# A change to a kernel

A Trainium2 kernel in Tile for eight cores. Each change is traced through the code before it is run; then its result is given, and at the end why.

## The inputs

From the reference program:

~~~python
kernel_name = 'mk_flamingo_gated_d1_seqx_r4_073d47'
~~~

The reference program's inputs, by name, type and shape, before any split over the cores:

~~~text
x: bfloat16 [32, 128, 256]
ctx_1024: bfloat16 [32, 128, 256]
g_xattn: bfloat16 [1]
g_ffn: bfloat16 [1]
L0_xattn_igate_w: bfloat16 [8, 768]
L0_xattn_igate_b: bfloat16 [8]
L0_xattn_fgate_w: bfloat16 [8, 768]
L0_xattn_fgate_b: bfloat16 [8]
L0_xattn_ln_scale: bfloat16 [256]
L0_ffn_wg: bfloat16 [256, 8]
L0_ffn_w1: bfloat16 [8, 256, 1024]
L0_ffn_b1: bfloat16 [8, 1024]
L0_ffn_w2: bfloat16 [8, 1024, 256]
L0_ffn_b2: bfloat16 [8, 256]
~~~

## The kernel

This version passes the check below. Parts that the changes do not touch are left out, as marked.

~~~python
import numpy as np
from concourse import mybir
import concourse.bass as bass
F32 = mybir.dt.float32
BF16 = mybir.dt.bfloat16
U32 = mybir.dt.uint32
I32 = mybir.dt.int32
ALU = mybir.AluOpType
ACT = mybir.ActivationFunctionType
AX = mybir.AxisListType
ET = mybir.EngineType
NB = 4
S = 128
D = 256
NH = 8
DH = 32
E = 8
H = 1024
HC = 8
C = 96
# ... lines 21 to 28 left out
def kernel(tc, ins, outs):
    nc = tc.nc
    x, ctx = ins["x"], ins["ctx_1024"]
    out = outs[0]
    w1, b1, w2, b2 = ins["L0_ffn_w1"], ins["L0_ffn_b1"], ins["L0_ffn_w2"], ins["L0_ffn_b2"]
    wg = ins["L0_ffn_wg"]
    with (
        tc.sbuf_pool(name="const", bufs=1) as cp,
        tc.sbuf_pool(name="work", bufs=2) as wp,
        tc.psum_pool(name="psum", bufs=8) as pp,
        tc.manual_schedule(engines={ET.PE, ET.Activation, ET.DVE, ET.Pool, ET.SP}),
    ):
# ... lines 41 to 67 stand in the diff
            b = cp.tile([128, HC, D], BF16, name=f"w2_{e}")
            nc.sync.dma_start(out=a[:], in_=w1[e].rearrange("(c p) h -> p c h", p=128))
            nc.sync.dma_start(out=b[:], in_=w2[e].rearrange("(c p) d -> p c d", p=128))
            w1_sb.append(a)
            w2_sb.append(b)
        def warm(n, cols=512):
            wt = one([128, 512], F32, "wt")
            for _ in range(n):
                nc.tensor.matmul(wt[:, 0:cols], lhsT=ones_b[:], rhs=ones_w[:, 0:cols], start=True, stop=True)
        ident = cp.tile([128, 128], BF16, name="ident")
        ident_f = cp.tile([128, 128], F32, name="ident_f")
        ones_b = cp.tile([128, 128], BF16, name="ones_b")
# ... lines 80 to 82 left out
        wpad = cp.tile([128, 7, NB, 64], BF16, name="wpad")
        a_st = cp.tile([128, 128], BF16, name="a_st")
        m_st = cp.tile([128, 128], BF16, name="m_st")
        zeros_f = cp.tile([32, 128], F32, name="zeros_f")
        mean_b = cp.tile([128, 128], BF16, name="mean_b")
        eps5 = cp.tile([128, 1], F32, name="eps5")
# ... lines 89 to 96 stand in the diff
        nc.vector.memset(wpad[:], 0.0)
        nc.vector.memset(eps5[:], 1e-5)
        nc.vector.memset(lnq[:], float(-0.5 * np.log(DH)))
        nc.vector.memset(brow[:], 0.0)
        nc.gpsimd.affine_select(out=ident[:], in_=ident[:], compare_op=ALU.not_equal, fill=1.0,
                                base=0, pattern=[[-1, 128]], channel_multiplier=1)
        nc.gpsimd.tensor_copy(ident_f[:], ident[:])
        nc.gpsimd.affine_select(out=maskT[:], in_=maskT[:], compare_op=ALU.is_ge, fill=MASKED,
                                base=0, pattern=[[1, 128]], channel_multiplier=-1)
        nc.gpsimd.memset(a_st[:], 0.0)
        nc.gpsimd.memset(m_st[:], 0.0)
        nc.gpsimd.memset(zeros_f[:], 0.0)
        sel = cp.tile([128, 32], BF16, name="sel")
        nc.gpsimd.tensor_add(sel[:], ident[:, 0:32], ident[:, 32:64])
        nsel = cp.tile([128, 32], BF16, name="nsel")
        nc.gpsimd.tensor_scalar_mul(nsel[:], sel[:], -1.0)
# ... lines 113 to 119 stand in the diff
        kT = [cp.tile([128, 2, 2, S], BF16, name=f"kT{g}") for g in range(2)]
# ... lines 121 to 147 stand in the diff
            brow[0:1, :].rearrange("p (k b h) -> p k b h", k=2, b=NB),
# ... lines 149 to 171 stand in the diff
                for n, c in enumerate((2, 3, 4, 5)):
# ... lines 173 to 178 stand in the diff
                pair = [one([128, 4, S], F32, "qk") for _ in range(2)]
                tiles += pair
                for i in range(2):
                    for c in range(2):
                        for j2 in range(2):
                            r0 = 32 * (2 * jj + j2)
                            o = pair[j2][:, 2 * i + c, :]
                            nc.tensor.matmul(o, lhsT=kT[g][r0:r0 + 32, c, i, :], rhs=xT[g][r0:r0 + 32, c, i, :],
                                             start=True, stop=False)
                            nc.tensor.matmul(o, lhsT=kT[g][r0:r0 + 32, c, i, :], rhs=nmu[g][r0:r0 + 32, i, :],
                                             start=False, stop=True)
                yield tiles
# ... lines 191 to 234 stand in the diff
        lt_tab = cp.tile([128, 8, 8], F32, name="lt_tab")
        nc.gpsimd.affine_select(out=ustrict[:], in_=ones_b[:], compare_op=ALU.is_gt, fill=0.0,
                                base=0, pattern=[[1, 128]], channel_multiplier=-1)
        nc.gpsimd.iota(iota1[:], pattern=[[1, C]], base=1, channel_multiplier=0,
                       allow_small_or_imprecise_dtypes=True)
        nc.gpsimd.iota(iota8[:], pattern=[[1, E]], base=0, channel_multiplier=0,
                       allow_small_or_imprecise_dtypes=True)
        nc.gpsimd.memset(mhalf[:], -0.5)
# ... lines 243 to 269 stand in the diff
            L = one([128, 4, S], F32, "L")
            nc.tensor.matmul(L[:], lhsT=ident[:], rhs=maskT[:].unsqueeze(1).to_broadcast([128, 4, S]),
# ... lines 272 to 287 stand in the diff
        x2 = cp.tile([128, NB, D], F32, name="x2")
        x2n = cp.tile([128, NB, D], BF16, name="x2n")
        m12 = cp.tile([128, NB, 3, E], BF16, name="m12")
        gk = cp.tile([128, NB, 2], F32, name="gk")
        posm = cp.tile([128, NB, E], BF16, name="posm")
        pos = cp.tile([128, NB, 2, E], F32, name="pos")
        P = [cp.tile([128, 2, E, C], BF16, name=f"P{g}") for g in range(2)]
        xg = [cp.tile([128, 2, E, C], BF16, name=f"xg{g}") for g in range(2)]
        def rstd_pool(mv, name):
            ve = wp.tile([128, 2], F32, name=name + "_ve")
            nc.gpsimd.tensor_scalar_add(ve[:], mv[:, :, 1], 1e-5)
            r = wp.tile([128, 2], F32, name=name)
            nc.gpsimd.tensor_tensor(out=r[:], in0=ve[:], in1=mhalf[:], op=ALU.pow)
            return r
        def rstd_act(mv, name):
            ve = wp.tile([128, 2], F32, name=name + "_ve")
            nc.scalar.activation(ve[:], mv[:, :, 1], ACT.Ln, bias=eps5[:])
            r = wp.tile([128, 2], F32, name=name)
            nc.scalar.activation(r[:], ve[:], ACT.Exp, scale=-0.5)
            return r
        def weigh(g, qks, cT):
            for j in range(4):
                nc.vector.tensor_tensor(out=cT[:, :, j].rearrange("p b c s -> p b (c s)"),
                                        in0=qks[j][:].rearrange("p (b c) s -> p b (c s)", b=2),
                                        in1=dT[g][:, :, j].rearrange("p b c s -> p b (c s)"), op=ALU.mult)
        def weigh_batch(g, i, qks, cT):
            for j in range(4):
                nc.vector.tensor_tensor(out=cT[:, i, j], in0=qks[j][:, 2 * i:2 * i + 2, :], in1=dT[g][:, i, j],
                                        op=ALU.mult)
        def value(g, i, cT):
            hv = one([128, NH, DH + 1], F32, "hv")
            for h in range(NH):
                nc.tensor.matmul(hv[:, h, :], lhsT=cT[:, i, h % 4, h // 4, :], rhs=vaug[:, 2 * g + i, h, :],
                                 start=(h == 0), stop=(h == 7))
            return hv
        def values(g, cT):
            hvs = []
            nr = wp.tile([128, 2, NH, 1], F32, name="nr")
            for i in range(2):
                hvs.append(value(g, i, cT))
                nc.vector.tensor_copy(nr[:, i, :, 0], hvs[i][:, :, DH])
            nc.vector.scalar_tensor_tensor(out=nr[:], in0=nr[:], scalar=-1.0, in1=nr[:], op0=ALU.mult, op1=ALU.max)
            return hvs, nr
        def normalize(g, hvs, nr):
            nc.vector.scalar_tensor_tensor(out=nr[:, :, :, 0], in0=nr[:, :, :, 0], scalar=1e-6,
                                           in1=en[:, 2 * g:2 * g + 2, :], op0=ALU.add, op1=ALU.max)
            nc.vector.reciprocal(nr[:], nr[:])
            hn = wp.tile([128, 2, NH, DH], F32, name="hn")
            for i in range(2):
                nc.vector.tensor_tensor(out=hn[:, i], in0=hvs[i][:, :, 0:DH],
                                        in1=nr[:, i].to_broadcast([128, NH, DH]), op=ALU.mult)
            return hn[:].rearrange("p b h d -> p b (h d)")
        def stats(src, name):
            mv = wp.tile([128, 2, 2], F32, name=name)
            sts = []
            for i in range(2):
                st = wp.tile([128, 6], F32, name=name + "_st")
                nc.vector.bn_stats(st[:], src(i))
                sts.append(st)
            for i in range(2):
                nc.vector.bn_aggr(mv[:, i, :], sts[i][:])
            return mv
        def scaled(hnf, mv):
            t = wp.tile([128, 2, D], F32, name="t")
            for i in range(2):
                nc.vector.scalar_tensor_tensor(out=t[:, i, :], in0=hnf[:, i, :], scalar=mv[:, i, 0:1], in1=lnsg[:],
                                               op0=ALU.subtract, op1=ALU.mult)
            return t
        def residual(g, t, r):
            for i in range(2):
                nc.vector.scalar_tensor_tensor(out=x2[:, 2 * g + i, :], in0=t[:, i, :], scalar=r[:, i:i + 1],
# ... lines 359 to 368 stand in the diff
            x2T = wp.tile([128, 2, 2, 2, 128], BF16, name="x2T")
            for n in range(2):
                xT_ps = one([128, 2, 2, 128], BF16, "xT_ps")
# ... lines 372 to 382 stand in the diff
                for n, (a, b) in enumerate(((0, 0), (0, 1), (1, 0))):
                    for c in range(2):
                        nc.tensor.matmul(lg[:, i, :], lhsT=x2T[:, a, i, c, :], rhs=wgh[:, b, c, :],
                                         start=(n == 0 and c == 0), stop=(n == 2 and c == 1))
            return lg
        def choose(g, lg):
            top = wp.tile([128, 2, 8], F32, name="top")
            idx = wp.tile([128, 2, 8], U32, name="idx")
            for i in range(2):
# ... lines 392 to 419 stand in the diff
            nc.tensor.matmul(pr[:], lhsT=ustrict[:], rhs=mg, start=True, stop=False)
            nc.tensor.matmul(pr[:, 1], lhsT=ones_b[:], rhs=mg[:, 0], start=False, stop=(g == 0))
            if g == 1:
                for n in range(2):
                    nc.tensor.matmul(pr[:, :, 0:2, :], lhsT=ones_b[:],
                                     rhs=m12[:, n:n + 1, 0:2, :].to_broadcast([128, 2, 2, E]),
                                     start=False, stop=(n == 1))
            nc.vector.scalar_tensor_tensor(out=posm[:, 2 * g:2 * g + 2, :], in0=pr[:, :, 2, :], scalar=1.0,
                                           in1=mg[:, :, 2, :], op0=ALU.add, op1=ALU.mult)
# ... lines 429 to 441 stand in the diff
            nc.gpsimd.tensor_tensor(out=dl[:], in0=dl[:], in1=r3[:], op=ALU.mult)
            th = wp.tile([128, 2], F32, name="th")
            nc.scalar.activation(th[:], dl[:], ACT.Tanh, scale=0.5)
# ... lines 445 to 526 stand in the diff
        hTs = {}
        def up(g, e):
            hT = wp.tile([128, HC, C], BF16, tag="hT", name="hT")
            hTs[(g, e)] = hT
            for hf in range(2):
                hps = one([128, 4, C], F32, "hps")
                for k in range(4):
                    hc = hf * 4 + k
                    for c in range(2):
                        nc.tensor.matmul(hps[:, k, :], lhsT=w1_sb[e][:, c, hc * 128:(hc + 1) * 128],
                                         rhs=xg[g][:, c, e, :], start=(c == 0), stop=(c == 1))
                if hf == 1 and (g == 1 or e in (0, 6, 7)):
                    hb = wp.tile([128, 4, C], F32, name="hb")
                    nc.vector.tensor_tensor(
                        out=hb[:], in0=hps[:],
                        in1=b1T[:, e * HC + 4:e * HC + 8].unsqueeze(2).to_broadcast([128, 4, C]), op=ALU.add)
                    nc.scalar.activation(hT[:, 4:8, :], hb[:], ACT.Gelu)
                else:
                    for k in range(4):
                        hc = hf * 4 + k
                        nc.scalar.activation(hT[:, hc, :], hps[:, k, :], ACT.Gelu,
                                             bias=b1T[:, e * HC + hc:e * HC + hc + 1])
        def down(g, e, halves=(0, 1)):
            hT = hTs[(g, e)]
            yp = one([128, len(halves), C], F32, "yp")
            for n, f in enumerate(halves):
# ... lines 553 to 556 left out
            nc.vector.tensor_tensor(out=yT[g][:, h0:h0 + n, e * C:(e + 1) * C], in0=yp[:],
                                    in1=b1T[:, 64 + 2 * e + h0:64 + 2 * e + h0 + n].unsqueeze(2).to_broadcast([128, n, C]),
                                    op=ALU.add)
        def back(g, ks):
            yb = one([128, len(ks), 2, 128], BF16, "yb")
            for n, k in enumerate(ks):
                for f in range(2):
                    nc.tensor.transpose(yb[:, n, f, :], yT[g][:, f, k * 128:(k + 1) * 128], ident[:])
# ... lines 565 to 567 left out
        def leftovers():
            flag = nc.values_load(over[0:1, 0:1], engines=[ET.PE, ET.Activation, ET.DVE, ET.SP, ET.Pool],
                                  min_val=0, max_val=1, skip_runtime_bounds_check_because="the flag is the result of a comparison")
            bank = one([128, 512], F32, "acc")
            accs[0] = bank[:].rearrange("p (i d) -> p i d", i=2)
            with tc.If(flag != 0, preferred_fallthrough_block=False):
                go = cp.tile([128, NB, E], F32, name="go")
                for g in range(2):
                    nc.vector.scalar_tensor_tensor(out=go[:, 2 * g:2 * g + 2], in0=posm[:, 2 * g:2 * g + 2, :],
                                                   scalar=float(C), in1=Gs[g][:], op0=ALU.is_gt, op1=ALU.mult)
                xo = cp.tile([128, 2, NB, 128], BF16, tag="big2", name="xo")
                for c in range(2):
                    for b in range(NB):
                        nc.tensor.matmul(bank[:, b * 128:(b + 1) * 128], lhsT=x2n[:, b, c * 128:(c + 1) * 128],
                                         rhs=ident[:], start=True, stop=True)
                    nc.vector.tensor_copy(xo[:, c], bank[:].rearrange("p (b s) -> p b s", b=NB))
                w1o = cp.tile([128, 2, H], BF16, tag="big3", name="w1o")
                w2o = cp.tile([128, HC, D], BF16, tag="big4", name="w2o")
                b1o = cp.tile([128, HC], F32, name="b1o")
                b2o = cp.tile([128, D], BF16, name="b2o")
                g1o = cp.tile([128, NB, 1], F32, name="g1o")
                ho = [cp.tile([128, 4, NB, 128], BF16, tag=f"big{n}", name=f"ho{n}") for n in range(2)]
                with tc.For_i(0, E, 1) as e:
                    nc.sync.dma_start(out=w1o[:], in_=w1[bass.ds(e, 1)].rearrange("o (c p) h -> p (o c) h", p=128))
                    nc.sync.dma_start(out=w2o[:], in_=w2[bass.ds(e, 1)].rearrange("o (c p) d -> p (o c) d", p=128))
                    nc.vector.tensor_copy(b1o[:], b1T[:, bass.ds(e * HC, HC)])
                    nc.sync.dma_start(out=b2o[:], in_=b2[bass.ds(e, 1)].rearrange("o d -> (o d)").partition_broadcast(128))
                    nc.vector.tensor_copy(g1o[:], go[:, :, bass.ds(e, 1)])
                    for hc in range(HC):
                        ho_ps = bank[:].rearrange("p (b s) -> p b s", b=NB)
# ... lines 598 to 610 left out
        def counts():
# ... lines 612 to 626 left out
            with tc.collective(replica_groups=GROUPS, shared_outs=[cnt_all[:]], sems=1) as cc:
                (recv,) = cc.sems
                inc = cc.remote_dma_broadcast_einops(cnt_all[:], cnt[:], remote_sem=recv, repeat="R p f -> S p R f")
# ... lines 630 to 644 left out
        def gates(g, off):
            kp = wp.tile([128, 2, 2, E], F32, name="kp")
            nc.gpsimd.tensor_tensor(out=kp[:], in0=pos[:, 2 * g:2 * g + 2],
                                    in1=off[:, 0:1, :].rearrange("p o (k e) -> p o k e", k=2).to_broadcast([128, 2, 2, E]),
                                    op=ALU.add)
            nc.gpsimd.tensor_scalar(kp[:], kp[:], CAP, None, ALU.is_lt)
            nc.gpsimd.tensor_tensor(out=kp[:], in0=kp[:], in1=m12[:, 2 * g:2 * g + 2, 0:2, :], op=ALU.mult)
            nc.gpsimd.tensor_tensor(out=kp[:], in0=kp[:],
                                    in1=gk[:, 2 * g:2 * g + 2, :].unsqueeze(3).to_broadcast([128, 2, 2, E]),
                                    op=ALU.mult)
            nc.gpsimd.tensor_tensor(out=Gs[g][:], in0=kp[:, :, 0, :], in1=kp[:, :, 1, :], op=ALU.add)
        def gated(g, i):
            if True:
                nc.vector.tensor_tensor(out=Gp[g][:, i], in0=P[g][:, i],
                                        in1=Gs[g][:, i, :].unsqueeze(2).to_broadcast([128, E, C]), op=ALU.mult)
        def turn(g):
            for i in range(2):
                pT_ps = one([128, K6, 128], BF16, "pT_ps")
                for k in range(K6):
                    nc.tensor.transpose(pT_ps[:, k, :],
                                        Gp[g][:, i].rearrange("p e c -> p (e c)")[:, k * 128:(k + 1) * 128], ident[:])
                nc.vector.tensor_copy(pgT[g][:, i], pT_ps[:])
                yield
        fin = [cp.tile([128, 2, D], BF16, name=f"fin{g}") for g in range(2)]
        fin_all = [cp.tile([128, 8, 2, D], BF16, name=f"fin_all{g}") for g in range(2)]
        def combine(g, k):
            if k == 0 and g == 1:
                accs[1] = one([128, 2, D], F32, "acc")[:]
# ... lines 673 to 675 left out
        def finish_group(g, pieces):
            fa_ = fin_all[g]
            w = 2 // pieces
            with tc.collective(replica_groups=GROUPS, shared_outs=[fa_[:]], sems=pieces) as cc:
                incs = []
                for n in range(pieces):
                    sl = slice(n * w, (n + 1) * w)
                    nc.vector.tensor_tensor(out=fin[g][:, sl], in0=accs[g][:, sl], in1=x2[:, 2 * g + n * w:2 * g + (n + 1) * w, :],
                                            op=ALU.add)
                    incs.append(cc.remote_dma_broadcast_einops(
                        fa_[:, :, sl].rearrange("p r i d -> p r (i d)"), fin[g][:, sl].rearrange("p i d -> p (i d)"),
                        remote_sem=cc.sems[n], repeat="R p f -> S p R f"))
                for n in range(pieces):
                    sl = slice(n * w, (n + 1) * w)
                    cc.wait_inc(cc.sems[n], incs[n], acquire=[fa_[:, :, sl]])
                    for i in range(n * w, (n + 1) * w):
                        nc.sync.dma_start(out=out[:, :, :].rearrange("(r b) s d -> b s r d", b=NB)[2 * g + i],
                                          in_=fa_[:, :, i, :])
        offs = []
        def side():
            weigh(1, qks1, cT[1])
            yield
            yield
            yield
            hv1, nr1 = values(1, cT[1])
            hnf = normalize(1, hv1, nr1)
            yield
            mv = stats(lambda i: hnf[:, i, :], "mv2")
            r = rstd_pool(mv, "r2")
            yield
            t = scaled(hnf, mv)
            residual(1, t, r)
            yield
            high(2)
            high(3)
            yield
            low(2)
            low(3)
            yield
            yield
            x2T = x2_turn(1)
            mv3 = stats(lambda i: x2[:, 2 + i, :], "mv3")
            r3 = rstd_pool(mv3, "r3")
            yield
            lg = logits(1, x2T)
            top = choose(1, lg)
# ... lines 722 to 749 stand in the diff
                back(0, (2, 3))
            next(s1, None)
            down(0, e)
            next(s1, None)
        up(1, 0)
# ... lines 755 to 757 left out
        for e in range(E):
# ... lines 759 to 766 left out
            if e == 3:
                next(t0)
                next(t0)
# ... lines 770 to 774 left out
            if e == 5:
                next(t1)
                next(t1)
# ... lines 778 to 793 left out
~~~

## The check

Each version is built for the chip and then run in the instruction-level simulator with its race detector on. The run must end, and the outputs must be finite and agree with the reference within bounds. A version can fail by a data race, a semaphore race, a deadlock, NaN or inf, wrong values, a read of memory that it has not written, or a refusal by the build. The simulator fills memory that was never written with NaN and refuses most reads of bytes that still belong to an earlier tile. Tile gives a tile its slot at its first write; tiles of one tag take their slots in the order in which the code first writes them, while other ready work may be reordered; a deadlock over slots is found when the kernel is built.

## Change 1, to the kernel above

~~~diff
--- before.py
+++ after.py
@@ -41,27 +41,28 @@
         def one(shape, dtype, name):
             return pp.tile(shape, dtype, tag="bank", name=name)
         x_sb = [cp.tile([128, 2, D], BF16, name=f"x_sb{g}") for g in range(2)]
-        c_sb = [cp.tile([128, 2, D], BF16, name=f"c_sb{g}") for g in range(2)]
+        c_all = cp.tile([128, NB, D], BF16, name="c_all")
+        c_sb = [c_all[:, 2 * g:2 * g + 2] for g in range(2)]
         gw_nat = cp.tile([16, 3 * D], BF16, name="gw_nat")
         gb_nat = cp.tile([1, 2, NH], BF16, name="gb_nat")
-        for g in range(2):
-            nc.sync.dma_start(out=x_sb[g][:], in_=x[2 * g:2 * g + 2].rearrange("b s d -> s b d"))
-            nc.scalar.dma_start(out=c_sb[g][:], in_=ctx[2 * g:2 * g + 2].rearrange("b s d -> s b d"))
-        nc.sync.dma_start(out=gw_nat[0:8, :], in_=ins["L0_xattn_igate_w"][:, :])
-        nc.sync.dma_start(out=gw_nat[8:16, :], in_=ins["L0_xattn_fgate_w"][:, :])
-        nc.scalar.preload_act_table_set("natural_log_exp_and_others")
         lns_b = cp.tile([128, D], BF16, name="lns_b")
         g_b = cp.tile([128, 2], BF16, name="g_b")
         wg_sb = cp.tile([128, 2, E], BF16, name="wg_sb")
         b12_nat = cp.tile([80, 128], BF16, name="b12_nat")
+        nc.sync.dma_start(out=x_sb[0][:], in_=x[0:2].rearrange("b s d -> s b d"))
+        nc.scalar.dma_start(out=c_all[:], in_=ctx[:, :, :].rearrange("b s d -> s b d"))
+        nc.sync.dma_start(out=x_sb[1][:], in_=x[2:4].rearrange("b s d -> s b d"))
+        nc.scalar.dma_start(out=gw_nat[0:8, :], in_=ins["L0_xattn_igate_w"][:, :])
+        nc.sync.dma_start(out=gw_nat[8:16, :], in_=ins["L0_xattn_fgate_w"][:, :])
+        nc.scalar.preload_act_table_set("natural_log_exp_and_others")
         nc.sync.dma_start(out=gb_nat[:, 0, :], in_=ins["L0_xattn_igate_b"][:].unsqueeze(0))
         nc.sync.dma_start(out=gb_nat[:, 1, :], in_=ins["L0_xattn_fgate_b"][:].unsqueeze(0))
+        nc.sync.dma_start(out=wg_sb[:], in_=wg.rearrange("(c p) e -> p c e", p=128))
+        nc.sync.dma_start(out=b12_nat[0:64, :], in_=b1.rearrange("e (c p) -> (e c) p", p=128))
+        nc.sync.dma_start(out=b12_nat[64:80, :], in_=b2.rearrange("e (c p) -> (e c) p", p=128))
         nc.sync.dma_start(out=g_b[:, 0:1], in_=ins["g_xattn"][:].partition_broadcast(128))
         nc.sync.dma_start(out=g_b[:, 1:2], in_=ins["g_ffn"][:].partition_broadcast(128))
         nc.sync.dma_start(out=lns_b[:], in_=ins["L0_xattn_ln_scale"][:].partition_broadcast(128))
-        nc.sync.dma_start(out=wg_sb[:], in_=wg.rearrange("(c p) e -> p c e", p=128))
-        nc.sync.dma_start(out=b12_nat[0:64, :], in_=b1.rearrange("e (c p) -> (e c) p", p=128))
-        nc.sync.dma_start(out=b12_nat[64:80, :], in_=b2.rearrange("e (c p) -> (e c) p", p=128))
         w1_sb, w2_sb = [], []
         for e in range(E):
             a = cp.tile([128, 2, H], BF16, name=f"w1_{e}")
@@ -89,8 +90,8 @@
         lnq = cp.tile([128, 1], F32, name="lnq")
         brow = cp.tile([128, 64], BF16, name="brow")
         vaug = cp.tile([128, NB, NH, DH + 1], BF16, name="vaug")
+        nc.vector.memset(ones_b[:], 1.0)
         nc.vector.memset(ident[:], 0.0)
-        nc.vector.memset(ones_b[:], 1.0)
         nc.vector.memset(ones_w[:], 0.0)
         nc.vector.memset(maskT[:], 0.0)
         nc.vector.memset(mean_b[:], -1.0 / D)
@@ -113,7 +114,7 @@
         nc.gpsimd.memset(vaug[:, :, :, DH:DH + 1], 1.0)
         for g in range(2):
             nc.gpsimd.tensor_copy(vaug[:, 2 * g:2 * g + 2, :, 0:DH],
-                                  c_sb[g][:].rearrange("p b (h d) -> p b h d", h=NH))
+                                  c_sb[g].rearrange("p b (h d) -> p b h d", h=NH))
         warm(4)
         mv1 = cp.tile([128, NB, 2], F32, name="mv1")
         xT = [cp.tile([128, 2, 2, S], BF16, name=f"xT{g}") for g in range(2)]
@@ -121,27 +122,33 @@
         nmu = [cp.tile([128, 2, S], BF16, name=f"nmu{g}") for g in range(2)]
         tps = [[one([128, 2, 2, S], BF16, f"tp{g}{n}") for n in range(2)] for g in range(2)]
         gwT_ps = one([128, 6, 16], BF16, "gwT_ps")
-        for g in range(2):
-            for n, src in enumerate((x_sb[g], c_sb[g])):
-                for i in range(2):
-                    for c in range(2):
-                        nc.tensor.transpose(tps[g][n][:, c, i, :], src[:, i, c * 128:(c + 1) * 128], ident[:])
+        for g, n in ((0, 0), (0, 1), (1, 1), (1, 0)):
+            src = (x_sb[g], c_sb[g])[n]
+            for i in range(2):
+                for c in range(2):
+                    nc.tensor.transpose(tps[g][n][:, c, i, :], src[:, i, c * 128:(c + 1) * 128], ident[:])
         for c in range(6):
             nc.tensor.transpose(gwT_ps[:, c, :], gw_nat[:, c * 128:(c + 1) * 128], ident[0:16, 0:16])
         sts = [cp.tile([128, 6], F32, name=f"st1_{b}") for b in range(NB)]
-        for b in range(NB):
+        for b in range(3):
             nc.vector.bn_stats(sts[b][:], x_sb[b // 2][:, b % 2, :])
-        for b in range(NB):
-            nc.vector.bn_aggr(mv1[:, b, :], sts[b][:])
         nc.scalar.copy(xT[0][:], tps[0][0][:])
         nc.vector.tensor_copy(kT[0][:], tps[0][1][:])
+        nc.vector.tensor_copy(kT[1][:], tps[1][1][:])
         nc.scalar.copy(xT[1][:], tps[1][0][:])
-        nc.scalar.copy(kT[1][:], tps[1][1][:])
+        nc.vector.bn_stats(sts[3][:], x_sb[1][:, 1, :])
         for b in range(NB):
             nc.vector.tensor_copy(
                 wpad[:, 0:6, b, :].rearrange("p c (k j) -> p c k j", k=2)[:, :, :, b * 8:b * 8 + 8],
                 gwT_ps[:].rearrange("p c (k j) -> p c k j", k=2))
+        for b in range(NB):
+            nc.vector.bn_aggr(mv1[:, b, :], sts[b][:])
         nc.vector.tensor_tensor(out=wpad[:, 6], in0=wpad[:, 0], in1=wpad[:, 1], op=ALU.add)
+        mu_ps = [one([128, 2, S], F32, f"mu_ps{g}") for g in range(2)]
+        for g in range(2):
+            for c in range(2):
+                nc.tensor.matmul(mu_ps[g][:], lhsT=mean_b[:], rhs=xT[g][:, c], start=(c == 0), stop=(c == 1))
+            nc.scalar.copy(nmu[g][:], mu_ps[g][:])
         lnve = cp.tile([128, NB], F32, name="lnve")
         nc.scalar.activation(lnve[:], mv1[:, :, 1], ACT.Ln, bias=eps5[:])
         nc.gpsimd.tensor_copy(
@@ -149,23 +156,9 @@
             gb_nat[:].unsqueeze(2).to_broadcast([1, 2, NB, NH]))
         lnve_b = cp.tile([128, 2, NB, NH], F32, name="lnve_b")
         nc.gpsimd.tensor_copy(lnve_b[:], lnve[:].unsqueeze(1).unsqueeze(3).to_broadcast([128, 2, NB, NH]))
-        mu_ps = [one([128, 2, S], F32, f"mu_ps{g}") for g in range(2)]
-        for g in range(2):
-            for c in range(2):
-                nc.tensor.matmul(mu_ps[g][:], lhsT=mean_b[:], rhs=xT[g][:, c], start=(c == 0), stop=(c == 1))
-            nc.scalar.copy(nmu[g][:], mu_ps[g][:])
         lr_ps = one([64, S], F32, "lr_ps")
         gkv_ps = one([64, S], F32, "gkv_ps")
         gq_ps = one([64, S], F32, "gq_ps")
-        nc.tensor.matmul(lr_ps[:], lhsT=lnve_b[:].rearrange("p k b h -> p (k b h)"), rhs=ident_f[:],
-                         start=True, stop=True)
-        rrow = wp.tile([64, S], F32, name="rrow")
-        nc.scalar.activation(rrow[:], lr_ps[:], ACT.Exp, scale=-0.5)
-        for c in (0, 1, 6):
-            for b in range(NB):
-                src = xT[b // 2][:, c, b % 2, :] if c < 2 else nmu[b // 2][:, b % 2, :]
-                nc.tensor.matmul(gq_ps[:], lhsT=wpad[:, c, b, :], rhs=src,
-                                 start=(b == 0 and c == 0), stop=(b == 3 and c == 6))
         for g in range(2):
             for i in range(2):
                 b = 2 * g + i
@@ -173,6 +166,19 @@
                     nc.tensor.matmul(gkv_ps[:], lhsT=wpad[:, c, b, :], rhs=kT[g][:, c % 2, i, :],
                                      start=(b == 0 and n == 0), stop=False)
         nc.tensor.matmul(gkv_ps[:], lhsT=brow[:], rhs=ones_b[:], start=False, stop=True)
+        for c in (0, 1):
+            for b in range(NB):
+                nc.tensor.matmul(gq_ps[:], lhsT=wpad[:, c, b, :], rhs=xT[b // 2][:, c, b % 2, :],
+                                 start=(b == 0 and c == 0), stop=False)
+        nc.tensor.matmul(lr_ps[:], lhsT=lnve_b[:].rearrange("p k b h -> p (k b h)"), rhs=ident_f[:],
+                         start=True, stop=True)
+        for b in range(NB):
+            nc.tensor.matmul(gq_ps[:], lhsT=wpad[:, 6, b, :], rhs=nmu[b // 2][:, b % 2, :],
+                             start=False, stop=(b == 3))
+        rrow = wp.tile([64, S], F32, name="rrow")
+        nc.scalar.activation(rrow[:], lr_ps[:], ACT.Exp, scale=-0.5)
+        lrh = wp.tile([32, S], F32, name="lrh")
+        nc.scalar.copy(lrh[:], lr_ps[0:32, :])
         def scores(g):
             tiles = []
             for jj in range(2):
@@ -191,44 +197,60 @@
         sc0 = scores(0)
         next(sc0)
         qks0 = next(sc0)
-        warm(10)
+        wgf = cp.tile([128, 2, E], F32, name="wgf")
+        ones_f = cp.tile([128, 128], F32, name="ones_f")
+        nc.gpsimd.memset(ones_f[:], 1.0 / D)
+        nc.gpsimd.tensor_copy(wgf[:], wg_sb[:])
+        wgc = cp.tile([128, 2, E], F32, name="wgc")
+        wgh = cp.tile([128, 2, 2, E], BF16, name="wgh")
+        b1T = cp.tile([128, 80], F32, name="b1T")
+        wgm = one([128, E], F32, "wgm")
+        for c in range(2):
+            nc.tensor.matmul(wgm[:], lhsT=ones_f[:], rhs=wgf[:, c, :], start=(c == 0), stop=(c == 1))
+        b1T_ps = one([128, 80], BF16, "b1T_ps")
+        nc.tensor.transpose(b1T_ps[:], b12_nat[:], ident[0:80, 0:80])
         tg = cp.tile([128, 2], F32, name="tg")
         tgh = cp.tile([128, 2], F32, name="tgh")
         lnsg = cp.tile([128, D], F32, name="lnsg")
+        gt = wp.tile([64, S], F32, name="gt")
+        nc.vector.tensor_tensor(out=gt[:], in0=gq_ps[:], in1=rrow[:], op=ALU.mult)
+        nc.vector.tensor_tensor(out=gt[:], in0=gkv_ps[:], in1=gt[:], op=ALU.add)
+        fa = wp.tile([32, S], F32, name="fa")
+        fm = wp.tile([32, S], F32, name="fm")
+        nc.scalar.activation(fa[:], gt[32:64, :], ACT.Abs)
+        nc.scalar.activation(fa[:], fa[:], ACT.Exp, scale=-1.0)
+        nc.scalar.activation(fa[:], fa[:], ACT.Ln, bias=1.0)
         nc.scalar.activation(tg[:], g_b[:], ACT.Exp, scale=2.0)
+        nc.vector.tensor_scalar(fm[:], gt[32:64, :], 0.0, None, ALU.min)
+        nc.vector.tensor_tensor(out=wgc[:], in0=wgf[:], in1=wgm[:].unsqueeze(1).to_broadcast([128, 2, E]),
+                                op=ALU.subtract)
+        nc.vector.tensor_copy(b1T[:], b1T_ps[:])
+        ncs = wp.tile([32, S], F32, name="ncs")
+        nc.vector.tensor_tensor_scan(out=ncs[:], data0=fa[:], data1=fm[:], initial=0.0,
+                                     op0=ALU.add, op1=ALU.subtract)
+        na = wp.tile([32, S], F32, name="na")
+        nc.vector.scalar_tensor_tensor(out=na[:], in0=ncs[:], scalar=-1.0, in1=gt[0:32, :],
+                                       op0=ALU.mult, op1=ALU.subtract)
+        nc.scalar.copy(a_st[0:32, :], na[:])
+        nc.gpsimd.tensor_tensor(out=a_st[32:64, :], in0=na[:], in1=a_st[0:32, :], op=ALU.subtract)
+        nm = wp.tile([32, S], F32, name="nm")
+        nc.vector.tensor_tensor_scan(out=nm[:], data0=na[:], data1=zeros_f[:], initial=3.0e38,
+                                     op0=ALU.min, op1=ALU.add)
+        mr = wp.tile([32, S], F32, name="mr")
+        nc.vector.scalar_tensor_tensor(out=mr[:], in0=lrh[:], scalar=-0.5, in1=nm[:],
+                                       op0=ALU.mult, op1=ALU.add)
+        nc.vector.tensor_copy(m_st[0:32, :], mr[:])
+        nd = wp.tile([32, S], F32, name="nd")
+        nc.vector.tensor_tensor(out=m_st[32:64, :], in0=mr[:], in1=m_st[0:32, :], op=ALU.subtract)
+        nc.vector.tensor_tensor(out=nd[:], in0=nm[:], in1=ncs[:], op=ALU.add)
         nc.gpsimd.tensor_scalar_add(tg[:], tg[:], 1.0)
         nc.vector.reciprocal(tg[:], tg[:])
         nc.gpsimd.tensor_scalar(tg[:], tg[:], -2.0, 1.0, ALU.mult, ALU.add)
         nc.gpsimd.tensor_scalar_mul(lnsg[:], lns_b[:], tg[:, 0:1])
         nc.gpsimd.tensor_scalar_mul(tgh[:, 0:1], tg[:, 1:2], 0.5)
         nc.gpsimd.tensor_scalar_mul(tgh[:, 1:2], tg[:, 1:2], -0.5)
-        gt = wp.tile([64, S], F32, name="gt")
-        nc.vector.tensor_tensor(out=gt[:], in0=gq_ps[:], in1=rrow[:], op=ALU.mult)
-        nc.vector.tensor_tensor(out=gt[:], in0=gkv_ps[:], in1=gt[:], op=ALU.add)
-        fa = wp.tile([32, S], F32, name="fa")
-        nc.scalar.activation(fa[:], gt[32:64, :], ACT.Abs)
-        nc.scalar.activation(fa[:], fa[:], ACT.Exp, scale=-1.0)
-        nc.scalar.activation(fa[:], fa[:], ACT.Ln, bias=1.0)
-        lf = wp.tile([32, S], F32, name="lf")
-        nc.vector.scalar_tensor_tensor(out=lf[:], in0=gt[32:64, :], scalar=0.0, in1=fa[:],
-                                       op0=ALU.min, op1=ALU.subtract)
-        cs = wp.tile([32, S], F32, name="cs")
-        nc.vector.tensor_tensor_scan(out=cs[:], data0=lf[:], data1=zeros_f[:], initial=0.0,
-                                     op0=ALU.add, op1=ALU.add)
-        na = wp.tile([32, S], F32, name="na")
-        nc.vector.tensor_tensor(out=na[:], in0=cs[:], in1=gt[0:32, :], op=ALU.subtract)
-        nm = wp.tile([32, S], F32, name="nm")
-        nc.vector.tensor_tensor_scan(out=nm[:], data0=na[:], data1=zeros_f[:], initial=3.0e38,
-                                     op0=ALU.min, op1=ALU.add)
-        nc.vector.tensor_copy(a_st[0:32, :], na[:])
-        mr = wp.tile([32, S], F32, name="mr")
-        nc.vector.scalar_tensor_tensor(out=mr[:], in0=lr_ps[0:32, :], scalar=-0.5, in1=nm[:],
-                                       op0=ALU.mult, op1=ALU.add)
-        nc.vector.tensor_tensor(out=a_st[32:64, :], in0=na[:], in1=a_st[0:32, :], op=ALU.subtract)
-        nc.vector.tensor_copy(m_st[0:32, :], mr[:])
-        nd = wp.tile([32, S], F32, name="nd")
-        nc.vector.tensor_tensor(out=m_st[32:64, :], in0=mr[:], in1=m_st[0:32, :], op=ALU.subtract)
-        nc.vector.tensor_tensor(out=nd[:], in0=nm[:], in1=cs[:], op=ALU.subtract)
+        nc.gpsimd.tensor_copy(wgh[:, 0], wgc[:])
+        nc.gpsimd.tensor_tensor(out=wgh[:, 1], in0=wgc[:], in1=wgh[:, 0], op=ALU.subtract)
         iota1 = cp.tile([128, C], BF16, name="iota1")
         iota8 = cp.tile([128, E], F32, name="iota8")
         mhalf = cp.tile([128, 2], F32, name="mhalf")
@@ -243,27 +265,6 @@
         nc.gpsimd.memset(lt_tab[:], 1.0)
         nc.gpsimd.affine_select(out=lt_tab[:], in_=lt_tab[:], compare_op=ALU.is_gt, fill=0.0,
                                 base=0, pattern=[[1, 8], [-1, 8]], channel_multiplier=0)
-        wgf = cp.tile([128, 2, E], F32, name="wgf")
-        ones_f = cp.tile([128, 128], F32, name="ones_f")
-        nc.gpsimd.memset(ones_f[:], 1.0 / D)
-        nc.gpsimd.tensor_copy(wgf[:], wg_sb[:])
-        wgc = cp.tile([128, 2, E], F32, name="wgc")
-        wgh = cp.tile([128, 2, 2, E], BF16, name="wgh")
-        b1T = cp.tile([128, 80], F32, name="b1T")
-        def router_weights_mm():
-            wgm = one([128, E], F32, "wgm")
-            for c in range(2):
-                nc.tensor.matmul(wgm[:], lhsT=ones_f[:], rhs=wgf[:, c, :], start=(c == 0), stop=(c == 1))
-            b1T_ps = one([128, 80], BF16, "b1T_ps")
-            nc.tensor.transpose(b1T_ps[:], b12_nat[:], ident[0:80, 0:80])
-            return wgm, b1T_ps
-        def router_weights(tiles):
-            wgm, b1T_ps = tiles
-            nc.vector.tensor_tensor(out=wgc[:], in0=wgf[:], in1=wgm[:].unsqueeze(1).to_broadcast([128, 2, E]),
-                                    op=ALU.subtract)
-            nc.gpsimd.tensor_copy(wgh[:, 0], wgc[:])
-            nc.gpsimd.tensor_tensor(out=wgh[:, 1], in0=wgc[:], in1=wgh[:, 0], op=ALU.subtract)
-            nc.vector.tensor_copy(b1T[:], b1T_ps[:])
         dT = [cp.tile([128, 2, 4, 2, S], BF16, tag=f"big{g}", name=f"dT{g}") for g in range(2)]
         en = cp.tile([128, NB, NH], F32, name="en")
         def mask():
@@ -272,16 +273,20 @@
                              start=True, stop=False)
             return L
         def decay(g, i, jj, L, act=True):
+            decay_a(g, i, jj, L)
+            decay_m(g, i, jj, L)
+            if act:
+                decay_exp(g, i, jj, L)
+        def decay_a(g, i, jj, L):
             k0 = 16 * g + 8 * i
             cols = nsel[:, k0:k0 + 8].rearrange("p (c j) -> p j c", c=2)[:, 2 * jj:2 * jj + 2, :]
             nc.tensor.matmul(L[:].rearrange("p (j c) s -> p j c s", j=2), lhsT=a_st[:],
                              rhs=cols.unsqueeze(3).to_broadcast([128, 2, 2, S]), start=False, stop=False)
+        def decay_m(g, i, jj, L):
             for n in range(4):
-                k = k0 + 4 * (n % 2) + 2 * jj + n // 2
+                k = 16 * g + 8 * i + 4 * (n % 2) + 2 * jj + n // 2
                 nc.tensor.matmul(L[:, n, :], lhsT=sel[:, k:k + 1].to_broadcast([128, 128]), rhs=m_st[:],
                                  start=False, stop=(n == 3))
-            if act:
-                decay_exp(g, i, jj, L)
         def decay_exp(g, i, jj, L):
             nc.scalar.activation(dT[g][:, i, 2 * jj:2 * jj + 2].rearrange("p j c s -> p (j c s)"),
                                  L[:].rearrange("p n s -> p (n s)"), ACT.Exp, bias=lnq[:])
@@ -359,10 +364,7 @@
                                                in1=x_sb[g][:, i, :], op0=ALU.mult, op1=ALU.add)
         x2h = cp.tile([128, 2, NB, D], BF16, tag="big4", name="x2h")
         def high(b):
-            if b < 2:
-                nc.scalar.copy(x2h[:, 0, b, :], x2[:, b, :])
-            else:
-                nc.gpsimd.tensor_copy(x2h[:, 0, b, :], x2[:, b, :])
+            nc.gpsimd.tensor_copy(x2h[:, 0, b, :], x2[:, b, :])
         def low(b):
             nc.vector.tensor_tensor(out=x2h[:, 1, b, :], in0=x2[:, b, :], in1=x2h[:, 0, b, :], op=ALU.subtract)
         def x2_turn(g):
@@ -372,11 +374,17 @@
                 for i in range(2):
                     for c in range(2):
                         nc.tensor.transpose(xT_ps[:, i, c, :], x2h[:, n, 2 * g + i, c * 128:(c + 1) * 128], ident[:])
-                if n == 0 and g == 0:
-                    nc.scalar.copy(x2T[:, n], xT_ps[:])
-                else:
-                    nc.vector.tensor_copy(x2T[:, n], xT_ps[:])
+                nc.vector.tensor_copy(x2T[:, n], xT_ps[:])
             return x2T
+        x2T0 = cp.tile([128, 2, 2, 2, 128], BF16, name="x2T0")
+        def x2_turn_f(i):
+            ps = one([128, 2, 128], F32, "x2f")
+            for c in range(2):
+                nc.tensor.transpose(ps[:, c, :], x2[:, i, c * 128:(c + 1) * 128], ident_f[:])
+            nc.scalar.copy(x2T0[:, 0, i], ps[:])
+            return ps
+        def low_f(i, ps):
+            nc.vector.tensor_tensor(out=x2T0[:, 1, i], in0=ps[:], in1=x2T0[:, 0, i], op=ALU.subtract)
         def logits(g, x2T):
             lg = one([128, 2, E], F32, "lg")
             for i in range(2):
@@ -392,28 +400,15 @@
                 nc.vector.max(top[:, i, :], lg[:, i, :])
             for i in range(2):
                 nc.vector.max_index(idx[:, i, :], top[:, i, :], lg[:, i, :])
-            idf = wp.tile([128, 2, 2], F32, name="idf")
-            nc.vector.tensor_copy(idf[:], idx[:, :, 0:2])
             mg = m12[:, 2 * g:2 * g + 2]
             nc.vector.tensor_tensor(out=mg[:, :, 0:2, :], in0=iota8[:].unsqueeze(1).unsqueeze(1).to_broadcast([128, 2, 2, E]),
-                                    in1=idf[:].unsqueeze(3).to_broadcast([128, 2, 2, E]), op=ALU.is_equal)
+                                    in1=idx[:, :, 0:2].unsqueeze(3).to_broadcast([128, 2, 2, E]), op=ALU.is_equal)
             nc.vector.tensor_tensor(out=mg[:, :, 2, :], in0=mg[:, :, 0, :], in1=mg[:, :, 1, :], op=ALU.add)
             return top
         def normed(g, mv3, r3):
-            nmr = wp.tile([128, 2], F32, name="nmr")
-            if g == 0:
-                nc.vector.scalar_tensor_tensor(out=nmr[:], in0=mv3[:, :, 0], scalar=-1.0, in1=r3[:],
-                                               op0=ALU.mult, op1=ALU.mult)
-            else:
-                nc.gpsimd.tensor_tensor(out=nmr[:], in0=mv3[:, :, 0], in1=r3[:], op=ALU.mult)
-                nc.gpsimd.tensor_scalar_mul(nmr[:], nmr[:], -1.0)
-            for i in range(2):
-                if g == 0:
-                    nc.scalar.activation(x2n[:, 2 * g + i, :], x2[:, 2 * g + i, :], ACT.Identity,
-                                         scale=r3[:, i:i + 1], bias=nmr[:, i:i + 1])
-                else:
-                    nc.gpsimd.tensor_scalar(x2n[:, 2 * g + i, :], x2[:, 2 * g + i, :], r3[:, i:i + 1],
-                                            nmr[:, i:i + 1], ALU.mult, ALU.add)
+            for i in range(2):
+                nc.gpsimd.tensor_scalar(x2n[:, 2 * g + i, :], x2[:, 2 * g + i, :], mv3[:, i, 0:1], r3[:, i:i + 1],
+                                        ALU.subtract, ALU.mult)
         def places(g):
             pr = one([128, 2, 3, E], F32, "pr")
             mg = m12[:, 2 * g:2 * g + 2]
@@ -429,13 +424,11 @@
             return pr
         def keep_pos(g, pr):
             nc.vector.tensor_copy(pos[:, 2 * g:2 * g + 2], pr[:, :, 0:2, :])
-        def onehot(g, hf):
-            if True:
-                for i in range(2):
-                    nc.vector.tensor_tensor(
-                        out=P[g][:, i, hf * 4:hf * 4 + 4, :], in0=iota1[:].unsqueeze(1).to_broadcast([128, 4, C]),
-                        in1=posm[:, 2 * g + i, hf * 4:hf * 4 + 4].unsqueeze(2).to_broadcast([128, 4, C]),
-                        op=ALU.is_equal)
+        def onehot(g, e0, n):
+            for i in range(2):
+                nc.vector.tensor_tensor(
+                    out=P[g][:, i, e0:e0 + n, :], in0=iota1[:].unsqueeze(1).to_broadcast([128, n, C]),
+                    in1=posm[:, 2 * g + i, e0:e0 + n].unsqueeze(2).to_broadcast([128, n, C]), op=ALU.is_equal)
         def split(g, top, r3):
             dl = wp.tile([128, 2], F32, name="dl")
             nc.gpsimd.tensor_tensor(out=dl[:], in0=top[:, :, 0], in1=top[:, :, 1], op=ALU.subtract)
@@ -445,82 +438,82 @@
             for k in range(2):
                 nc.gpsimd.tensor_scalar(gk[:, 2 * g:2 * g + 2, k], th[:], tgh[:, k:k + 1], tgh[:, 0:1],
                                         ALU.mult, ALU.add)
-        def dispatch(g, hf, c):
-            xp = one([128, 4, C], F32, "xp")
+        def dispatch(g, e0, n, c):
+            xp = one([128, n, C], F32, "xp")
             for i in range(2):
                 nc.tensor.matmul(xp[:], lhsT=x2n[:, 2 * g + i, c * 128:(c + 1) * 128],
-                                 rhs=P[g][:, i, hf * 4:hf * 4 + 4, :], start=(i == 0), stop=(i == 1))
+                                 rhs=P[g][:, i, e0:e0 + n, :], start=(i == 0), stop=(i == 1))
             if c == 0:
-                nc.vector.tensor_copy(xg[g][:, c, hf * 4:hf * 4 + 4, :], xp[:])
+                nc.vector.tensor_copy(xg[g][:, c, e0:e0 + n, :], xp[:])
             else:
-                nc.scalar.copy(xg[g][:, c, hf * 4:hf * 4 + 4, :], xp[:])
+                nc.scalar.copy(xg[g][:, c, e0:e0 + n, :], xp[:])
         cT = [cp.tile([128, 2, 4, 2, S], BF16, tag=f"big{2 + g}", name=f"cT{g}") for g in range(2)]
+        warm(4)
         Ls = [mask() for _ in range(4)]
         hv0, nr0 = [], [wp.tile([128, NH, 1], F32, name=f"nr0_{i}") for i in range(2)]
         hn0 = wp.tile([128, 2, NH, DH], F32, name="hn")
         hnf0 = hn0[:].rearrange("p b h d -> p b (h d)")
         mv0 = wp.tile([128, 2, 2], F32, name="mv2")
-        for i in range(2):
-            for jj in range(2):
-                decay(0, i, jj, Ls[2 * i + jj])
+        t0_ = wp.tile([128, 2, D], F32, name="t")
+        st20 = [wp.tile([128, 6], F32, name=f"st20_{i}") for i in range(2)]
+        todo = [(0, 0), (0, 1), (1, 0), (1, 1)]
+        decay_a(0, 0, 0, Ls[0])
+        decay_a(0, 0, 1, Ls[1])
+        for n, (i, jj) in enumerate(todo):
+            if n >= 2:
+                decay_a(0, i, jj, Ls[n])
+            decay_m(0, i, jj, Ls[n])
+            decay_exp(0, i, jj, Ls[n])
         nd_ps = one([128, 32], F32, "nd_ps")
         nc.tensor.transpose(nd_ps[:], nd[:], ident_f[0:32, 0:32])
         nc.scalar.activation(en[:].rearrange("p b h -> p (b h)"), nd_ps[:], ACT.Exp)
-        for i in range(2):
-            weigh_batch(0, i, qks0, cT[0])
-            decay(1, 0, i, mask())
-            hv0.append(value(0, i, cT[0]))
-            nc.scalar.activation(nr0[i][:, :, 0], hv0[i][:, :, DH], ACT.Abs)
+        late = [mask()]
+        decay(1, 0, 0, late[0], act=False)
+        weigh_batch(0, 0, qks0, cT[0])
+        hv0.append(value(0, 0, cT[0]))
+        nc.scalar.activation(nr0[0][:, :, 0], hv0[0][:, :, DH], ACT.Abs)
+        decay_exp(1, 0, 0, late[0])
+        decay(1, 0, 1, mask())
+        weigh_batch(0, 1, qks0, cT[0])
+        hv0.append(value(0, 1, cT[0]))
+        nc.scalar.activation(nr0[1][:, :, 0], hv0[1][:, :, DH], ACT.Abs)
+        decay(1, 1, 0, mask())
+        decay(1, 1, 1, mask())
         sc1 = scores(1)
-        late = [mask(), mask()]
         next(sc1)
+        qks1 = next(sc1)
         for i in range(2):
             nc.vector.scalar_tensor_tensor(out=nr0[i][:, :, 0], in0=nr0[i][:, :, 0], scalar=1e-6,
                                            in1=en[:, i, :], op0=ALU.add, op1=ALU.max)
             nc.vector.reciprocal(nr0[i][:], nr0[i][:])
             nc.vector.tensor_tensor(out=hn0[:, i], in0=hv0[i][:, :, 0:DH],
                                     in1=nr0[i][:].to_broadcast([128, NH, DH]), op=ALU.mult)
-        st20 = [wp.tile([128, 6], F32, name=f"st20_{i}") for i in range(2)]
-        for i in range(2):
             nc.vector.bn_stats(st20[i][:], hnf0[:, i, :])
-        for i in range(2):
             nc.vector.bn_aggr(mv0[:, i, :], st20[i][:])
+            nc.vector.scalar_tensor_tensor(out=t0_[:, i, :], in0=hnf0[:, i, :], scalar=mv0[:, i, 0:1], in1=lnsg[:],
+                                     op0=ALU.subtract, op1=ALU.mult)
         r0 = rstd_act(mv0, "r2")
-        decay(1, 1, 0, late[0])
-        decay(1, 1, 1, late[1], act=False)
-        qks1 = next(sc1)
-        wgm_ = router_weights_mm()
-        t0_ = scaled(hnf0, mv0)
         residual(0, t0_, r0)
-        high(0)
-        high(1)
-        router_weights(wgm_)
-        low(0)
-        low(1)
-        warm(4)
         mv30 = wp.tile([128, 2, 2], F32, name="mv3")
         st30 = [wp.tile([128, 6], F32, name=f"st30_{i}") for i in range(2)]
-        nc.vector.bn_stats(st30[0][:], x2[:, 0, :])
-        x2T0 = x2_turn(0)
-        decay_exp(1, 1, 1, late[1])
-        nc.scalar.preload_act_table_set("gelu_and_others")
-        nc.vector.bn_stats(st30[1][:], x2[:, 1, :])
+        xf = [x2_turn_f(i) for i in range(2)]
+        for i in range(2):
+            nc.vector.bn_stats(st30[i][:], x2[:, i, :])
+            low_f(i, xf[i])
         for i in range(2):
             nc.vector.bn_aggr(mv30[:, i, :], st30[i][:])
-        r30 = rstd_pool(mv30, "r3")
-        warm(2)
+        r30 = rstd_act(mv30, "r3")
+        nc.scalar.preload_act_table_set("gelu_and_others")
         lg0 = logits(0, x2T0)
         warm(5)
         top0 = choose(0, lg0)
         normed(0, mv30, r30)
         pr0 = places(0)
-        onehot(0, 0)
-        warm(5)
-        dispatch(0, 0, 0)
-        dispatch(0, 0, 1)
-        onehot(0, 1)
-        keep_pos(0, pr0)
-        split(0, top0, r30)
+        onehot(0, 0, 2)
+        warm(3)
+        dispatch(0, 0, 2, 0)
+        dispatch(0, 0, 2, 1)
+        onehot(0, 2, 2)
         K6 = E * C // 128
         yT = [cp.tile([128, 2, E * C], BF16, name=f"yT{g}") for g in range(2)]
         y = [cp.tile([128, K6, D], BF16, name=f"y{g}") for g in range(2)]
@@ -722,28 +715,33 @@
             normed(1, mv3, r3)
             yield
             pr = places(1)
-            onehot(1, 0)
+            onehot(1, 0, 4)
             split(1, top, r3)
             yield
-            onehot(1, 1)
+            onehot(1, 4, 4)
             yield
             offs.append(counts())
-            dispatch(1, 0, 0)
-            dispatch(1, 0, 1)
-            yield
-            dispatch(1, 1, 0)
-            dispatch(1, 1, 1)
+            dispatch(1, 0, 4, 0)
+            dispatch(1, 0, 4, 1)
+            yield
+            dispatch(1, 4, 4, 0)
+            dispatch(1, 4, 4, 1)
             yield
             keep_pos(1, pr)
             yield
         s1 = side()
         up(0, 0)
-        for hf in (1,):
-            dispatch(0, hf, 0)
-            dispatch(0, hf, 1)
+        dispatch(0, 2, 2, 0)
+        dispatch(0, 2, 2, 1)
+        onehot(0, 4, 4)
+        keep_pos(0, pr0)
+        split(0, top0, r30)
         for e in range(E):
             if e + 1 < E:
                 up(0, e + 1)
+            if e == 1:
+                dispatch(0, 4, 4, 0)
+                dispatch(0, 4, 4, 1)
             if e == 4:
                 back(0, (0, 1))
             if e == 7:
~~~

### Trace

1. The diff in order.
- Loads: `c_all` replaces two `c_sb` tiles; `c_sb[g]` becomes a slice. DMA order and queues change.
- Memsets: `ones_b` goes before `ident`.
- Front end: transposes run (0,0),(0,1),(1,1),(1,0); `kT[1]` moves to VectorE; the `bn_stats`/`bn_aggr` order changes; `mu_ps` moves up.
- Gates: `gkv_ps` is written before `gq_ps` and `lr_ps`; `lrh` is new.
- Router weights move up and become inline; `warm(10)` goes; the scan uses `ncs`, `fm`; the `a_st` writes go to ScalarE and GpSimd.
- `decay` splits in three; x2 of group 0 is transposed in fp32 into `x2T0`.
- `choose` reads `idx` directly; `normed` runs on GpSimd; `onehot`/`dispatch` take `(e0, n)`.
- The group 0 tail interleaves differently.

2. Do the `c_sb` views cover what is read? `c_all[:, 2 * g:2 * g + 2]` is [128, 2, 256]. One DMA fills all four batches. The transposes index `src[:, i, ...]`, i = 0, 1, and the `vaug` copy calls `.rearrange` on the slice. Both fit. `gw_nat` rows 0:8 and 8:16 still arrive, on different queues, and Tile makes the transposes wait for both.

3. PSUM slots, 8 of tag "bank", in first-write order. wt(1), tp00(2), tp01(3), tp11(4), tp10(5), gwT(6), mu0(7), mu1(8). gkv(9) needs wt released, and wt has no reader. gq(10) and lr(11) need the copies `xT[0]` and `kT[0]`, which wait only for transposes. qk 12 to 15 need the `kT[1]`, `xT[1]`, `wpad` and `nmu[0]` copies; wgm(16) needs `nmu[1]`. All are ahead on ScalarE or VectorE and rest on PE work already issued.

4. b1T(17): can its slot wait for something behind it? gkv, gq, lr, four qk and wgm may fill all 8. lr is freed by `rrow` and `lrh`, both early on ScalarE; gq and gkv by the two `gt` operations, which precede the `b1T_ps` copy on VectorE. The `gt` operations need gq, gkv and `rrow`, all from PE work before b1T. No cycle.

5. The new `warm(4)` and four masks. Live are qk ×4. wt(18) and L19 to L22 need gkv, gq, lr, wgm, b1T and wt gone. wgm goes by `wgc` and b1T by its copy, neither of which depends on the masks. Four qk and four L make exactly 8. nd_ps(23) needs one L freed: `decay_exp(0, i, jj, Ls[n])` precedes the `en` activation on ScalarE, and the decays precede the nd transpose on PE.

6. A middle trip: late(24) takes L1, hv(25) takes L2, mask(26) takes L3. `decay_exp(1, 0, 0, late[0])` stands behind the `Abs` of hv0[0] on ScalarE. That needs `value(0, 0)`, which needs `weigh_batch(0, 0)`, which needs `dT[0]` batch 0, already exponentiated. mask(26) on PE needs only L3's exp, queued earlier. `weigh_batch(0, 1)` then frees the four qk. hv(27), masks 28 and 29, and qk 30 to 33 follow: hv ×2 plus qk ×4 leave two banks, freed by the remaining exps. Even a strict rotation puts tile 33 on hv0[0], freed by `hn0`, which does not read `qks1`.

7. The tail: qks1 holds four banks until `weigh(1, qks1, cT[1])` at the first `next(s1, None)`. `pr0` now lives until the later `keep_pos(0, pr0)`. That makes five held, three left for wt, xp, hps. Each xp is copied by VectorE or ScalarE before anything queued behind it needs a later bank. `keep_pos` follows `dispatch(0, 2, 2, 0)` on VectorE, and with three circulating banks that dispatch gets one. It closes.

8. Is `gq_ps` still one group? c = 0, 1 over four batches starts only at (0, 0) and then `stop=False`; after lr, which is another bank, four `wpad[:, 6]` matmuls end with `stop=(b == 3)`. The page on PSUM in the Trainium skill says a first matmul clears bits only in its own bank and quadrants, so lr's start does not disturb gq. `nmu` is written before, by `nc.scalar.copy(nmu[g][:], ...)`.

9. The scan signs. Before, cs added min(f,0) − fa. Now the state becomes (fa + state) − fm, which is −cs if op0 takes data0 and the state and op1 takes data1; the retained `nm` scan, min then add zeros, uses that same form. `na` = −ncs − i = cs − i. `nd` = nm + ncs = nm − cs. Consistent. `lrh` copies `lr_ps[0:32, :]`, so `mr` reads the same values.

10. The `a_st` move: `nc.gpsimd.tensor_tensor(out=a_st[32:64, :], in0=na[:], in1=a_st[0:32, :]...)`. Inputs are SBUF at partitions 0 to 31, output at 32 to 63. Neither is PSUM. Does GpSimd allow the shift? The Trainium skill's GPSIMD page says each core works on its native 16 partitions for `tensor_tensor`, and does not state whether output may start in another quadrant. The producers are VectorE and ScalarE, so their semaphores order the reads; the earlier Pool memset of `a_st` is tracked too. This step stays partly open, as a build rule or a wrong-partition risk.

11. The fp32 transposes: `ps` is [128, 2, 128] F32, 1 KiB. `ident_f` is F32, like x2; `nd` uses the same pairing. ScalarE writes `x2T0[:, 0, i]`, VectorE writes `x2T0[:, 1, i]` from `ps` and that result, so the two PSUM reads are ordered by the dependency. `logits` reads `x2T[:, a, i, c, :]`; a and i both filled. `x2h` batches 0 and 1 are now never written, but `x2_turn(1)` reads only 2 and 3.

12. `choose`: `iota8` F32 against `idx` U32, output BF16. The VectorE page says integer operands are converted to fp32, exact for 0 to 7. `normed`: (x2 − mean)·r3 with two F32 [128, 1] scalars, the same value as before.

13. Expert ranges. `up(0, 0)` and `up(0, 1)` need experts 0, 1: `dispatch(0, 0, 2, c)`. `up(0, 2)` at e = 1 and `up(0, 3)` at e = 2 need `dispatch(0, 2, 2, c)`, issued before the loop. `up(0, 4)` at e = 3 needs `dispatch(0, 4, 4, c)`, issued at e == 1; `onehot(0, 4, 4)` came before. Every xg part is written first.

14. Pool and VectorE crossing: the Pool `tg` add stands behind the `a_st` subtraction, which needs `na` and the ScalarE copy; `reciprocal(tg)` stands after `nd` on VectorE. The VectorE work before it needs nothing from those Pool operations, so it resolves. `wgh`, `lnsg`, `b1T` are written before `logits`, `t0_` and `up`. `rstd_act(mv30, "r3")` stands before the gelu table preload and all decay exps precede it.

15. SBUF growth is about 2 KiB for `x2T0` and 1 KiB for `lrh`, with `idf` and `nmr` gone; the total cannot be formed.

16. Weighing: slots, values and write-before-read close. The riskiest new access is the GpSimd write to `a_st[32:64]`; its ordering closes on `nc.scalar.copy(a_st[0:32, :], na[:])`, its partition shift only by absence of a conflict seen. The forecast is a pass; next likeliest is a refusal there.

Verdict before the run: it passes the check (chance of passing: 77 in 100).

### Result

The version passed the check.

## Why change 1 passed

A near version deadlocked:

~~~text
concourse.bass_interp.DeadlockException: Deadlock detected!
Tile wt_431 (needed by I-432, InstMatmult from kernel.py::77) is waiting for a slot of tag 'bank' of pool 'psum' (bufs=8); all of that tag's slots are held by L_423, L_425, L_427, L_429, qk_311, qk_312, qk_329, qk_330.
If the tiles on a line above must be live at the same time, raise bufs= for their tag or give some of them another tag.
Core 0, ins I-433, InstMatmult from kernel.py::77 deadlocked waiting for instruction I-432, InstMatmult from kernel.py::77 to start in instruction I-433
[cut]
~~~

From that version to this one:

~~~diff
--- before.py
+++ after.py
@@ -449,6 +449,6 @@
                 nc.scalar.copy(xg[g][:, c, e0:e0 + n, :], xp[:])
         cT = [cp.tile([128, 2, 4, 2, S], BF16, tag=f"big{2 + g}", name=f"cT{g}") for g in range(2)]
+        warm(4)
         Ls = [mask() for _ in range(4)]
-        warm(4)
         hv0, nr0 = [], [wp.tile([128, NH, 1], F32, name=f"nr0_{i}") for i in range(2)]
         hn0 = wp.tile([128, 2, NH, DH], F32, name="hn")
~~~

The easiest place to break is the bank budget before the first decay products. `tc.psum_pool(name="psum", bufs=8)` gives tag "bank" eight slots. The four `qks0` tiles stay live until both `weigh_batch` calls have read them, and those reads need `dT[0]`. `Ls = [mask() for _ in range(4)]` takes the other four. Each `L` is freed only by its `decay_exp`, after `decay_a` and `decay_m` on the tensor queue.

Here `warm(4)` precedes the masks. Its `wt` tile is first written while only the four `qk` tiles must stay; the older tiles drain through `rrow`, `lrh`, the `gt` operations, `wgc` and the `b1T` copy. Nothing reads `wt`, so its slot returns after its four matmuls and the fourth mask can have it.

In the near version `warm(4)` follows the masks. The message shows `wt_431`, needed by I-432, facing four `L` and four `qk` tiles. The decay matmuls that would free an `L` come later on that same manually scheduled queue, so I-433 and all after it wait. The deciding rule, a slot at first write in code order, comes from the stated checker rules; the message confirms the holders. The near version gives no program, so nothing would reach a chip; this version on a chip is not run.

The trace in hindsight. The forecast was right. Step 5 decided it: it places `wt` before the four `L` tiles and counts four `qk` plus four `L` as exactly 8, with `wt` gone; step 3 had already noted that `wt` has no reader. Step 6 carries the release order on. Step 16 ranked the GpSimd write to `a_st[32:64, :]` above this place, although the near version broke here. Step 10 rested on no stated rule for the partition shift; the pass shows that the build and simulator accept it, and the chip is not run. Step 7 argued from three circulating banks without assigning each tile; the pass settles that no slot deadlock arises there.

To carry over. When a scratch matmul is added or moved near a point where live tiles fill every slot of its tag, count the tiles held at its first write and check whether the work that frees one stands behind it on the same queue.
